# A change to a kernel

A Trainium2 kernel in Tile. Each change is traced through the code before it is run; then its result is given, and at the end why.

## The inputs

From the reference program:

~~~python
kernel_name = 'mk_gps_d1_gnn_r16_cd2c35'
~~~

The reference program's inputs, by name, type and shape:

~~~text
x: float32 [625, 1024]
src: int32 [20000]
dst: int32 [20000]
L0_gnn_W_self0: float32 [1024, 1024]
L0_gnn_W_neigh0: float32 [1024, 1024]
L0_gnn_b0: float32 [1024]
L0_gnn_W_self1: float32 [1024, 1024]
L0_gnn_W_neigh1: float32 [1024, 1024]
L0_gnn_b1: float32 [1024]
L0_mix_Wq: float32 [1024, 1024]
L0_mix_Wk: float32 [1024, 1024]
L0_mix_Wv: float32 [1024, 1024]
L0_mix_Wo: float32 [1024, 1024]
L0_mix_bo: float32 [1024]
L0_ffn_router_w: float32 [1024, 8]
L0_ffn_w1: float32 [8, 1024, 1024]
L0_ffn_w2: float32 [8, 1024, 1024]
L0_ffn_shared_gate_up: float32 [1024, 2048]
L0_ffn_shared_down: float32 [1024, 1024]
L0_ffn_shared_gate_w: float32 [1024, 1]
~~~

## The kernel

This version passes the check below.

~~~python
from contextlib import ExitStack
import concourse.bass as bass
import concourse.tile as tile
from concourse import mybir
from concourse.bass import ds
from concourse._compat import with_exitstack
from concourse.masks import make_identity
F32 = mybir.dt.float32
F32R = mybir.dt.float32r
F16 = mybir.dt.float16
BF16 = mybir.dt.bfloat16
I32 = mybir.dt.int32
U32 = mybir.dt.uint32
AF = mybir.ActivationFunctionType
ALU = mybir.AluOpType
AX = mybir.AxisListType
N = 625
T = 125
NT = N // T
NP = N + 1
D = 1024
KT = D // 128
E = 20000
SUB = 5
NSUB = E // (T * SUB)
GS = 6
HW = 313
NE = 8
CAP = 256
OVB = 6
ROWS = NE * CAP + OVB * 128
PARTS = ((0, 314), (314, 312))
EPS = 1e-5
MAGIC = 1.5 * 2.0 ** 23
@with_exitstack
def gps_layer(ctx: ExitStack, tc: tile.TileContext, x, src, dst,
              ws0, wn0, b0, ws1, wn1, b1, wq, wk, wv, wo, bo,
              router_w, w1, w2, sgu, sdown, sgw, out):
    nc = tc.nc
    const = ctx.enter_context(tc.tile_pool(name="const", bufs=1))
    big = ctx.enter_context(tc.tile_pool(name="big", bufs=6))
    wts = ctx.enter_context(tc.tile_pool(name="wts", bufs=3))
    tmp = ctx.enter_context(tc.tile_pool(name="tmp", bufs=3))
    small = ctx.enter_context(tc.tile_pool(name="small", bufs=4))
    psum = ctx.enter_context(tc.tile_pool(name="psum", bufs=8, space=bass.MemoryType.PSUM))
    dram = ctx.enter_context(tc.tile_pool(name="dram", bufs=1, space=bass.MemoryType.DRAM))
    def slot_t(name, dt=F32R):
        t = big.tile([128, KT, NP], dt, name=name, tag="big")
        return t
    def slot_n(name, dt=F32):
        t = big.tile([128, NT, D], dt, name=name, tag="big")
        return t
    def bank(name="ps"):
        return psum.tile([128, 512], F32, name=name, tag="ps")
    def split(srcap, hi, lo, eng=None):
        nc.scalar.copy(hi, srcap)
        (eng or nc.vector).tensor_sub(lo, srcap, hi.bitcast(F32))
    class Stream:
        def __init__(self, ahead, pool=wts, tag="wraw", pair=None):
            self.pool, self.tag, self.pair, self.ready = pool, tag, pair, []
            self.todo, self.loaded, self.ahead, self.raw = [], 0, ahead, {}
            self.used = 0
            self.stop = None
        def add(self, ap):
            self.todo.append(ap)
        def load(self, upto):
            while self.loaded < min(upto, len(self.todo), self.stop or upto):
                ap = self.todo[self.loaded]
                r = self.pool.tile([128, D], F32, name="wraw", tag=self.tag)
                v = r.rearrange("p (a b) -> p a b", b=ap.shape[2])
                nc.sync.dma_start(v, ap)
                self.raw[self.loaded] = r
                self.loaded += 1
        def next(self, eng=None):
            if self.ready:
                return self.ready.pop(0)
            i = self.used
            self.used += 1
            self.load(max(i + self.ahead, i + 1))
            ap = self.todo[i]
            r = self.raw.pop(i)
            if self.pair is not None:
                hi, lo = self.pair[:, i % 2, 0, :], self.pair[:, i % 2, 1, :]
            else:
                hi = wts.tile([128, D], F32R, name="whi", tag="whi")
                lo = wts.tile([128, D], F32R, name="wlo", tag="wlo")
            split(r, hi, lo, eng)
            b = ap.shape[2]
            return (hi.rearrange("p (a b) -> p a b", b=b), lo.rearrange("p (a b) -> p a b", b=b))
    st = Stream(3)
    def cols_ap(w, o):
        return w.rearrange("(k p) n -> p k n", p=128)[:, :, o * 128:(o + 1) * 128]
    def rows_ap(w, half, u):
        return w.rearrange("(k p) n -> p k n", p=128)[:, 2 * u:2 * u + 2, half * 512:(half + 1) * 512]
    def pair_aps(w):
        v = w.rearrange("(k p) n -> p k n", p=128)
        return [v[:, 4 * g:4 * g + 4, q * 256:(q + 1) * 256] for q in range(4) for g in range(2)]
    def add_ws(w, base=0):
        for o in range(KT):
            st.add(cols_ap(w, base + o))
    def add_ts(w):
        for half in range(2):
            for u in range(4):
                st.add(rows_ap(w, half, u))
    add_ws(wk)
    add_ts(wq)
    add_ts(wv)
    add_ts(wo)
    add_ts(wn0)
    add_ws(ws0)
    add_ts(wn1)
    add_ts(ws1)
    for o in range(KT):
        st.add(cols_ap(sgu, o))
        st.add(cols_ap(sgu, KT + o))
    for e in range(NE):
        for a in pair_aps(w1[e]):
            st.add(a)
        add_ts(w2[e])
    st.stop = len(st.todo)
    add_ts(sdown)
    def ts_half(xh, xl, accs, first=True, last=True, step=None):
        for u in range(4):
            wh, wl = st.next()
            for t in range(NT):
                c = slice(t * T, (t + 1) * T)
                for k in range(2):
                    kt = 2 * u + k
                    f = first and kt == 0
                    s = last and kt == KT - 1
                    nc.tensor.matmul(accs[t][:T, :], xh[:, kt, c], wh[:, k, :], start=f, stop=False)
                    nc.tensor.matmul(accs[t][:T, :], xh[:, kt, c], wl[:, k, :], start=False, stop=False)
                    nc.tensor.matmul(accs[t][:T, :], xl[:, kt, c], wh[:, k, :], start=False, stop=s)
            if step:
                step(u)
    def ws_tile(xh, xl, accs, parts, last=True, w=None, step=None):
        wh, wl = w or st.next()
        for kt in range(KT):
            for (c0, n), ps in zip(parts, accs):
                c = slice(c0, c0 + n)
                s = last and kt == KT - 1
                nc.tensor.matmul(ps[:, :n], wh[:, kt, :], xh[:, kt, c], start=kt == 0, stop=False)
                nc.tensor.matmul(ps[:, :n], wh[:, kt, :], xl[:, kt, c], start=False, stop=False)
                nc.tensor.matmul(ps[:, :n], wl[:, kt, :], xh[:, kt, c], start=False, stop=s)
            if step:
                step()
    ident = const.tile([128, 128], F32, name="ident")
    make_identity(nc, ident)
    iota = const.tile([128, N], F16, name="iota")
    nc.gpsimd.iota(iota, pattern=[[1, N]], base=0, channel_multiplier=0,
                   allow_small_or_imprecise_dtypes=True)
    ones = const.tile([128, 128], F32, name="ones")
    nc.vector.memset(ones, 1.0)
    eps = const.tile([128, 1], F32, name="eps")
    nc.vector.memset(eps, EPS)
    mid = const.tile([128, 1], F32, name="mid")
    nc.vector.memset(mid, -2000.0 / 4096.0)
    edges = big.tile([128, 4, SUB * T], F32, name="edges", tag="big")
    ei = big.tile([128, 2, SUB * T], I32, name="ei", tag="big")
    nc.sync.dma_start(ei[:NSUB, 0, :], src.rearrange("(p c) -> p c", p=NSUB))
    nc.sync.dma_start(ei[:NSUB, 1, :], dst.rearrange("(p c) -> p c", p=NSUB))
    nc.vector.tensor_copy(edges[:NSUB, 0:2, :], ei[:NSUB])
    edt = const.tile([128, 2 * SUB, NSUB], F32, name="edt")
    sval = const.tile([128, SUB, NSUB], F32, name="sval")
    pse = bank("psed").rearrange("p (a b) -> p a b", b=NSUB)
    for i in range(2 * SUB):
        nc.tensor.transpose(pse[:T, i, :], edges[:NSUB, i // SUB, (i % SUB) * T:(i % SUB + 1) * T],
                            ident[:NSUB, :NSUB])
    nc.vector.tensor_copy(edt[:T], pse[:T, :2 * SUB, :])
    esrc, edst = edt[:T, :SUB, :], edt[:T, SUB:, :]
    nc.vector.tensor_scalar(sval[:T], esrc, float(HW), None, op0=ALU.is_ge)
    nc.vector.scalar_tensor_tensor(esrc, sval[:T], -float(HW), esrc, op0=ALU.mult, op1=ALU.add)
    nc.vector.tensor_scalar(sval[:T], sval[:T], 4095.0, 1.0, op0=ALU.mult, op1=ALU.add)
    ext = const.tile([32, 8], F32, name="ext")
    nc.vector.reduce_max(ext[:NSUB, 0:1], edges[:NSUB, 1, :], axis=AX.X)
    nc.vector.tensor_reduce(ext[:NSUB, 1:2], edges[:NSUB, 1, :], axis=AX.X, op=ALU.min)
    nc.vector.tensor_scalar(ext[:NSUB, 2:4], ext[:NSUB, 0:2], float(T), None, op0=ALU.is_ge)
    for j in range(2, NT):
        nc.vector.scalar_tensor_tensor(ext[:NSUB, 2:4], ext[:NSUB, 0:2], float(j * T), ext[:NSUB, 2:4],
                                       op0=ALU.is_ge, op1=ALU.add)
    nc.vector.tensor_tensor(ext[:NSUB, 4:5], ext[:NSUB, 2:3], ext[:NSUB, 3:4], op=ALU.not_equal)
    nc.vector.scalar_tensor_tensor(ext[:NSUB, 5:6], ext[:NSUB, 4:5], float(NT), ext[:NSUB, 2:3],
                                   op0=ALU.mult, op1=ALU.max)
    psl = bank("pssel")
    nc.tensor.transpose(psl[:1, :NSUB], ext[:NSUB, 5:6], ident[:NSUB, :NSUB])
    sel = const.tile([1, NSUB], I32, name="sel")
    nc.vector.tensor_copy(sel, psl[:1, :NSUB])
    zeros = const.tile([128, 128], F16, name="zeros")
    nc.vector.memset(zeros, 0.0)
    def layernorm(xt, yt):
        stt = small.tile([128, 2, 6], F32, name="bnst")
        for h in range(2):
            nc.vector.bn_stats(stt[:T, h, :], xt[:, h * 512:(h + 1) * 512])
        mv = small.tile([128, 2], F32, name="mv")
        nc.vector.bn_aggr(mv[:T], stt[:T])
        a = small.tile([128, 1], F32, name="lna")
        nc.vector.tensor_scalar(a[:T], mv[:T, 1:2], EPS, None, op0=ALU.add)
        y = small.tile([128, 1], F32, name="lny")
        nc.scalar.activation(y[:T], a[:T], AF.Sqrt)
        nc.vector.reciprocal(y[:T], y[:T])
        z = small.tile([128, 1], F32, name="lnz")
        nc.vector.scalar_tensor_tensor(z[:T], y[:T], y[:T, 0:1], a[:T], op0=ALU.mult, op1=ALU.mult)
        nc.vector.tensor_scalar(z[:T], z[:T], -0.5, 1.5, op0=ALU.mult, op1=ALU.add)
        nc.vector.tensor_mul(y[:T], y[:T], z[:T])
        nc.vector.tensor_scalar(yt, xt, mv[:T, 0:1], y[:T, 0:1], op0=ALU.subtract, op1=ALU.mult)
    def to_t(nat, t, hi, lo):
        for g in range(2):
            ps = bank("pst").rearrange("p (a b) -> p a b", b=128)
            for k in range(4):
                kt = 4 * g + k
                nc.tensor.transpose(ps[:, k, :T], nat[:, kt * 128:(kt + 1) * 128], ident[:T, :T])
            split(ps[:, :, :T], hi[:, 4 * g:4 * g + 4, t * T:(t + 1) * T],
                  lo[:, 4 * g:4 * g + 4, t * T:(t + 1) * T])
    def pad(*tiles):
        for t in tiles:
            nc.vector.memset(t[:, :, N:NP].bitcast(F32), 0.0)
    def recip(dsttile, a, scratch):
        nc.vector.reciprocal(dsttile, a)
        nc.vector.scalar_tensor_tensor(scratch, dsttile, -1.0, a, op0=ALU.mult, op1=ALU.mult)
        nc.vector.tensor_scalar(scratch, scratch, 2.0, None, op0=ALU.add)
        nc.vector.tensor_mul(dsttile, dsttile, scratch)
    at_ctx = ExitStack()
    atp = at_ctx.enter_context(tc.tile_pool(name="atp", bufs=1))
    ath = atp.tile([128, NT, NP], F32R, name="ath")
    atl = atp.tile([128, NT, NP], F32R, name="atl")
    araw = slot_n("araw")
    hotb = big.tile([128, 2 * SUB, N + HW], F16, name="hotb", tag="big")
    pa, counted = [], [None]
    def one_hots(u):
        for i in range(SUB):
            ohd, ohs = hotb[:T, u % 2 * SUB + i, :N], hotb[:T, u % 2 * SUB + i, N:]
            nc.vector.tensor_scalar(ohd, iota[:T], edst[:, i, u:u + 1], None, op0=ALU.is_equal)
            nc.vector.tensor_scalar(ohs, iota[:T, :HW], esrc[:, i, u:u + 1], sval[:T, i, u:u + 1],
                                    op0=ALU.is_equal, op1=ALU.mult)
    def count(u):
        if u % GS == 0:
            pa[:] = [bank("pa") for _ in range(NT)]
            for j in range(NT):
                nc.tensor.matmul(pa[j][:T, :HW], zeros[:T, :T], iota[:T, :HW], start=True, stop=False)
        v = nc.tensor.value_load(sel[0:1, u:u + 1], min_val=0, max_val=NT)
        for arm in tc.Switch({mybir.EngineType.PE: v}, NT + 1):
            for i in range(SUB):
                h = hotb[:T, u % 2 * SUB + i, :]
                for j in range(NT) if arm == NT else (arm,):
                    nc.tensor.matmul(pa[j][:T, :HW], h[:, j * T:(j + 1) * T], h[:, N:], start=False, stop=False)
        if u % GS == GS - 1 or u == NSUB - 1:
            for j in range(NT):
                nc.tensor.matmul(pa[j][:T, :HW], zeros[:T, :T], iota[:T, :HW], start=False, stop=True)
            for j in range(NT):
                ct = tmp.tile([128, 2, HW], F32, name="ct", tag="tmp")
                c1, c0 = ct[:T, 0, :], ct[:T, 1, :]
                nc.scalar.activation(c1, pa[j][:T, :HW], AF.Identity, bias=mid[:T], scale=2.0 ** -12)
                nc.vector.tensor_scalar(c1, c1, MAGIC, MAGIC, op0=ALU.add, op1=ALU.subtract)
                a0, a1 = araw[:T, j, :HW], araw[:T, j, HW:NP]
                if u < GS:
                    nc.vector.scalar_tensor_tensor(a0, c1, -4096.0, pa[j][:T, :HW], op0=ALU.mult, op1=ALU.add)
                    nc.gpsimd.tensor_copy(a1, c1)
                else:
                    nc.vector.scalar_tensor_tensor(c0, c1, -4096.0, pa[j][:T, :HW], op0=ALU.mult, op1=ALU.add)
                    nc.gpsimd.tensor_add(a0, a0, c0)
                    counted[0] = nc.gpsimd.tensor_add(a1, a1, c1)
    xnh, xnl = slot_t("xnh"), slot_t("xnl")
    pad(xnh, xnl)
    xts = big.tile([128, NT, D], F32, name="xts", tag="big")
    for t in range(NT):
        nc.sync.dma_start(xts[:T, t, :], x[t * T:(t + 1) * T, :])
    for t in range(NT):
        xt = xts[:, t, :]
        layernorm(xt[:T], xt[:T])
        to_t(xt[:T], t, xnh, xnl)
        if t == 0:
            one_hots(0)
    knat = slot_n("knat")
    ksum = const.tile([128, KT], F32, name="ksum")
    krs = const.tile([128, KT], F32, name="krs")
    kscr = const.tile([128, KT], F32, name="kscr")
    kqb = big.tile([128, 8, 640], F32, name="kqb", tag="big")
    def keys_back(o):
        ke = kqb[:, o % 3, :N]
        for t0, n in ((0, 3), (3, 2)):
            ps = bank("pskt").rearrange("p (a b) -> p a b", b=128)
            for t in range(n):
                nc.tensor.transpose(ps[:T, t, :], ke[:, (t0 + t) * T:(t0 + t + 1) * T], ident)
            nc.scalar.copy(knat[:T, t0:t0 + n, o * 128:(o + 1) * 128], ps[:T, :n, :])
    def keys_exp(o):
        ke = kqb[:, o % 3, :N]
        mx = small.tile([128, 2], F32, name="mx")
        nc.vector.reduce_max(mx[:, 0:1], ke, axis=AX.X)
        nc.vector.tensor_scalar(mx[:, 1:2], mx[:, 0:1], -1.0, None, op0=ALU.mult)
        nc.scalar.activation(ke, ke, AF.Exp, bias=mx[:, 1:2], accum_out=ksum[:, o:o + 1])
    wk_now, kps = [None, None], [None]
    def keys_step(s):
        o, i, h = s // 4, s // 2 % 2, s % 2
        if i == 0 and h == 0:
            wk_now[0] = wk_now[1] or st.next()
        if i == 1 and h == 0 and o < KT - 1:
            wk_now[1] = st.next(nc.gpsimd)
        if h == 0:
            kps[0] = bank("psk")
        wh, wl = wk_now[0]
        c0, n = PARTS[i]
        c, ps = slice(c0, c0 + n), kps[0]
        for kt in range(4 * h, 4 * h + 4):
            nc.tensor.matmul(ps[:, :n], wh[:, kt, :], xnh[:, kt, c], start=kt == 0, stop=False)
            nc.tensor.matmul(ps[:, :n], wh[:, kt, :], xnl[:, kt, c], start=False, stop=False)
            nc.tensor.matmul(ps[:, :n], wl[:, kt, :], xnh[:, kt, c], start=False, stop=kt == KT - 1)
        if h == 1:
            n = min(n, N - c0)
            nc.scalar.copy(kqb[:, o % 3, c0:c0 + n], ps[:, :n])
    for u in range(NSUB):
        if u + 1 < NSUB:
            one_hots(u + 1)
        if u >= 2 and (u - 2) % 4 == 3:
            keys_exp((u - 2) // 4)
        if u >= 4 and (u - 4) % 4 == 3:
            keys_back((u - 4) // 4)
        keys_step(u)
        count(u)
    keys_exp(KT - 1)
    def mean_counts():
        for j in range(NT):
            dg = small.tile([128, 4], F32, name="dg")
            nc.vector.reduce_sum(dg[:T, 0:1], araw[:T, j, :N], axis=AX.X)
            nc.vector.tensor_scalar(dg[:T, 1:2], dg[:T, 0:1], 1.0, None, op0=ALU.max)
            recip(dg[:T, 2:3], dg[:T, 1:2], dg[:T, 3:4])
            nc.vector.tensor_scalar(araw[:T, j, :N], araw[:T, j, :N], dg[:T, 2:3], None, op0=ALU.mult)
    def adjacency():
        for j in range(NT):
            for s0, n in ((0, 3), (3, 2)):
                ps = bank("psat").rearrange("p (a b) -> p a b", b=128)
                for s in range(n):
                    nc.tensor.transpose(ps[:T, s, :T], araw[:T, j, (s0 + s) * T:(s0 + s + 1) * T], ident[:T, :T])
                c = slice(j * T, (j + 1) * T)
                split(ps[:T, :n, :T], ath[:T, s0:s0 + n, c], atl[:T, s0:s0 + n, c])
        for a in (ath, atl):
            nc.vector.memset(a[:T, :, N:NP].bitcast(F32), 0.0)
    xsd = dram.tile([ROWS, D], F32, name="xsd")
    ysd = dram.tile([ROWS, D], F32, name="ysd")
    zt = const.tile([128, 256], F32, name="zt")
    nc.gpsimd.memset(zt, 0.0)
    zrows = [(xsd, r) for r in range(0, ROWS, 256)] + [(ysd, r) for r in range(NE * CAP, ROWS, 256)]
    with tc.issue_after(counted[0].ins):
        for buf, r in zrows:
            nc.gpsimd.dma_start(buf[r:r + 256, :].rearrange("(p a) (c d) -> p (a c) d", p=128, d=256),
                                zt[:, None, :].to_broadcast([128, 8, 256]))
    qt = slot_t("qt", F32)
    def queries_back(half, t, q):
        qf = q.rearrange("p h d -> p (h d)")
        pt = bank("psqt").rearrange("p (a b) -> p a b", b=128)
        for k in range(4):
            nc.tensor.transpose(pt[:, k, :T], qf[:T, k * 128:(k + 1) * 128], ident[:T, :T])
        nc.scalar.copy(qt[:, 4 * half:4 * half + 4, t * T:(t + 1) * T], pt[:, :, :T])
    def queries(half, accs):
        for t in range(NT):
            ps = accs[t][:T, :].rearrange("p (h d) -> p h d", d=64)
            q = kqb[:, 3 + t, :512].rearrange("p (h d) -> p h d", d=64)
            qm = small.tile([128, 3, 8], F32, name="qm")
            nc.vector.reduce_max(qm[:T, 0, :], ps, axis=AX.X)
            nc.vector.tensor_tensor(q[:T], ps, qm[:T, 0, :, None].to_broadcast([T, 8, 64]), op=ALU.subtract)
            nc.scalar.activation(q[:T], q[:T], AF.Exp)
            nc.vector.reduce_sum(qm[:T, 0, :], q[:T], axis=AX.X)
            recip(qm[:T, 1, :], qm[:T, 0, :], qm[:T, 2, :])
            nc.vector.tensor_tensor(q[:T], q[:T], qm[:T, 1, :, None].to_broadcast([T, 8, 64]), op=ALU.mult)
            yield half, t, q
    accs = [bank("psq") for _ in range(NT)]
    ts_half(xnh, xnl, accs, step=lambda u: keys_back(KT - 1) if u == 1 else None)
    back = iter(list(queries(0, accs)))
    accs = [bank("psq") for _ in range(NT)]
    ts_half(xnh, xnl, accs, step=lambda u: [queries_back(*a) for a in (next(back, None), next(back, None)) if a])
    back = iter(list(queries(1, accs)))
    mean_counts()
    vnat = slot_n("vnat")
    for half in range(2):
        accs = [bank("psv") for _ in range(NT)]
        ts_half(xnh, xnl, accs,
                step=lambda u: [queries_back(*a) for a in (next(back, None), next(back, None)) if a])
        if half == 0:
            adjacency()
        for t in range(NT):
            (nc.scalar.copy if t % 2 else nc.vector.tensor_copy)(
                vnat[:T, t, half * 512:(half + 1) * 512], accs[t][:T, :])
    recip(krs, ksum, kscr)
    nc.vector.tensor_scalar(krs, krs, 0.125, None, op0=ALU.mult)
    cbd = const.tile([128, KT, 128], F32, name="cbd", tag="shared")
    nc.gpsimd.memset(cbd, 0.0)
    for o in range(KT):
        ps = bank("psc")
        for t in range(NT):
            c = slice(o * 128, (o + 1) * 128)
            nc.tensor.matmul(ps[:, :128], knat[:T, t, c], vnat[:T, t, c], start=t == 0, stop=t == NT - 1)
        for h in range(2):
            r = slice(h * 64, (h + 1) * 64)
            nc.vector.tensor_scalar(cbd[r, o, r], ps[r, r], krs[r, o:o + 1], None, op0=ALU.mult)
    aoh, aol = slot_t("aoh"), slot_t("aol")
    for o in range(KT):
        for c0, n in PARTS:
            n = min(n, N - c0)
            ps = bank("psa")
            nc.tensor.matmul(ps[:, :n], cbd[:, o, :], qt[:, o, c0:c0 + n], start=True, stop=True)
            split(ps[:, :n], aoh[:, o, c0:c0 + n], aol[:, o, c0:c0 + n])
    bsum = const.tile([128, D], F32, name="bsum", tag="shared")
    btmp = tmp.tile([128, D], F32, name="btmp", tag="tmp")
    nc.gpsimd.dma_start(bsum[:T], b1[None, :].to_broadcast([T, D]))
    nc.gpsimd.dma_start(btmp[:T], bo[None, :].to_broadcast([T, D]))
    nc.gpsimd.tensor_add(bsum[:T], bsum[:T], btmp[:T])
    accd = dram.tile([N, D], F32, name="accd")
    for half in range(2):
        hs = slice(half * 512, (half + 1) * 512)
        accs = [bank("pso") for _ in range(NT)]
        ts_half(aoh, aol, accs)
        for t in range(NT):
            xr = tmp.tile([128, 512], F32, name="xr", tag="tmp")
            nc.gpsimd.dma_start(xr[:T], x[t * T:(t + 1) * T, hs])
            nc.gpsimd.tensor_add(xr[:T], xr[:T], bsum[:T, hs])
            nc.vector.tensor_add(xr[:T], accs[t][:T, :], xr[:T])
            nc.gpsimd.dma_start(accd[t * T:(t + 1) * T, hs], xr[:T])
    b0n = const.tile([KT, 128], F32, name="b0n")
    nc.gpsimd.dma_start(b0n, b0.rearrange("(k p) -> k p", p=128))
    b0t = const.tile([128, KT], F32, name="b0t")
    psb = bank("psb")
    nc.tensor.transpose(psb[:, :KT], b0n, ident[:KT, :KT])
    nc.vector.tensor_copy(b0t, psb[:, :KT])
    def neighbours(xh, xl, gh, gl):
        for half in range(2):
            hs = slice(half * 512, (half + 1) * 512)
            accs = [bank("psg") for _ in range(NT)]
            ts_half(xh, xl, accs)
            for t in range(NT):
                split(accs[t][:T, :], gh[:T, t, hs], gl[:T, t, hs])
    g0h, g0l = slot_n("g0h", F32R), slot_n("g0l", F32R)
    neighbours(xnh, xnl, g0h, g0l)
    hth, htl = slot_t("hth"), slot_t("htl")
    pad(hth, htl)
    for o in range(KT):
        accs = [bank("psh") for _ in PARTS]
        ws_tile(xnh, xnl, accs, PARTS, last=False)
        fo = slice(o * 128, (o + 1) * 128)
        for (c0, n), ps in zip(PARTS, accs):
            c = slice(c0, c0 + n)
            for s in range(NT):
                nc.tensor.matmul(ps[:, :n], g0h[:T, s, fo], ath[:T, s, c], start=False, stop=False)
                nc.tensor.matmul(ps[:, :n], g0h[:T, s, fo], atl[:T, s, c], start=False, stop=False)
                nc.tensor.matmul(ps[:, :n], g0l[:T, s, fo], ath[:T, s, c], start=False, stop=s == NT - 1)
            n = min(n, N - c0)
            c = slice(c0, c0 + n)
            hr = tmp.tile([128, 314], F32, name="hr", tag="tmp")
            nc.scalar.activation(hr[:, :n], ps[:, :n], AF.Relu, bias=b0t[:, o:o + 1])
            split(hr[:, :n], hth[:, o, c], htl[:, o, c])
    g1h, g1l = slot_n("g1h", F32R), slot_n("g1l", F32R)
    neighbours(hth, htl, g1h, g1l)
    x2 = slot_n("x2")
    for half in range(2):
        hs = slice(half * 512, (half + 1) * 512)
        accs = [bank("psx") for _ in range(NT)]
        ts_half(hth, htl, accs, last=False)
        for t in range(NT):
            c = slice(t * T, (t + 1) * T)
            ps = accs[t][:T, :]
            for s in range(NT):
                nc.tensor.matmul(ps, ath[:T, s, c], g1h[:T, s, hs], start=False, stop=False)
                nc.tensor.matmul(ps, atl[:T, s, c], g1h[:T, s, hs], start=False, stop=False)
                nc.tensor.matmul(ps, ath[:T, s, c], g1l[:T, s, hs], start=False, stop=s == NT - 1)
            nc.gpsimd.dma_start(x2[:T, t, hs], accd[c, hs])
            nc.vector.tensor_add(x2[:T, t, hs], ps, x2[:T, t, hs])
    at_ctx.close()
    xfh, xfl = slot_t("xfh"), slot_t("xfl")
    pad(xfh, xfl)
    late = ctx.enter_context(tc.tile_pool(name="late", bufs=1))
    rwf = late.tile([128, KT, 10], F32, name="rwf")
    nc.gpsimd.memset(rwf, 0.0)
    nc.gpsimd.dma_start(rwf[:, :, 0:NE], router_w.rearrange("(k p) e -> p k e", p=128))
    nc.gpsimd.dma_start(rwf[:, :, NE:NE + 1], sgw.rearrange("(k p) e -> p k e", p=128))
    rwh = late.tile([128, KT, 10], F32R, name="rwh")
    rwl = late.tile([128, KT, 10], F32R, name="rwl")
    split(rwf, rwh, rwl)
    xfn = slot_n("xfn")
    sth = stl = None
    lgt = late.tile([16, NP], F32, name="lgt")
    def logits():
        for c0, n in PARTS:
            ps = bank("psr")
            c = slice(c0, c0 + n)
            for kt in range(KT):
                nc.tensor.matmul(ps[:10, :n], rwh[:, kt, :], xfh[:, kt, c], start=kt == 0, stop=False)
                nc.tensor.matmul(ps[:10, :n], rwh[:, kt, :], xfl[:, kt, c], start=False, stop=False)
                nc.tensor.matmul(ps[:10, :n], rwl[:, kt, :], xfh[:, kt, c], start=False, stop=kt == KT - 1)
            nc.vector.tensor_copy(lgt[:10, c], ps[:10, :n])
    SPARTS = ((0, 3 * T - 1), (3 * T - 1, NP - 3 * T + 1))
    def shared_mul(o, g, u):
        for i, (c0, n) in enumerate(SPARTS):
            n = min(n, N - c0)
            sx = tmp.tile([128, 3 * T], F32, name="sgt", tag="tmp")
            nc.scalar.activation(sx[:, :n], g[i][:, :n], AF.Silu)
            nc.vector.tensor_mul(sx[:, :n], sx[:, :n], u[i][:, :n])
            split(sx[:, :n], sth[:, o, c0:c0 + n], stl[:, o, c0:c0 + n])
    for t in range(NT):
        layernorm(x2[:T, t, :], xfn[:T, t, :])
        to_t(xfn[:T, t, :], t, xfh, xfl)
        if t == 2:
            wg, wu = st.next(), st.next()
            ga, up = [bank("psga")], [bank("psup")]
            ws_tile(xfh, xfl, ga, SPARTS[:1], w=wg)
            ws_tile(xfh, xfl, up, SPARTS[:1], w=wu)
    ga.append(bank("psga"))
    up.append(bank("psup"))
    ws_tile(xfh, xfl, ga[1:], SPARTS[1:], w=wg)
    ws_tile(xfh, xfl, up[1:], SPARTS[1:], w=wu)
    logits()
    sth, stl = slot_t("sth"), slot_t("stl")
    shared_mul(0, ga, up)
    it8 = late.tile([128, NE], F32, name="it8")
    nc.gpsimd.iota(it8, pattern=[[1, NE]], base=0, channel_multiplier=0,
                   allow_small_or_imprecise_dtypes=True)
    e256 = late.tile([128, NE], F32, name="e256")
    nc.vector.tensor_scalar(e256, it8, float(CAP), None, op0=ALU.mult)
    onesb = late.tile([128, 128], BF16, name="onesb")
    nc.vector.memset(onesb, 1.0)
    before = late.tile([128, 128], BF16, name="before")
    jp = late.tile([128, 128], F32, name="jp")
    nc.gpsimd.iota(jp, pattern=[[1, 128]], base=0, channel_multiplier=-1,
                   allow_small_or_imprecise_dtypes=True)
    nc.vector.tensor_scalar(before, jp, 0.0, None, op0=ALU.is_gt)
    def rt(name, *shape, dt=F32):
        return late.tile([128, *shape], dt, name=name)
    bc = lambda ap, n: ap[:, :, None].to_broadcast([T, NT, n])
    b8 = lambda ap: ap[:, None, :].to_broadcast([T, NT, NE])
    for o in range(1, KT):
        if o == 2:
            lg = rt("lg", NT, 10)
            pst = bank("pslt").rearrange("p (t e) -> p t e", e=32)
            for t in range(NT):
                nc.tensor.transpose(pst[:T, t, :10], lgt[:10, t * T:(t + 1) * T], ident[:10, :10])
            nc.vector.tensor_copy(lg[:T], pst[:T, :NT, :10])
            pm, pq, pscr = rt("pm", NT), rt("pq", NT), rt("pscr", NT)
            prob = rt("prob", NT, NE)
            nc.vector.reduce_max(pm[:T], lg[:T, :, :NE], axis=AX.X)
            nc.vector.tensor_tensor(prob[:T], lg[:T, :, :NE], bc(pm[:T], NE), op=ALU.subtract)
            nc.scalar.activation(prob[:T], prob[:T], AF.Exp)
            nc.vector.reduce_sum(pm[:T], prob[:T], axis=AX.X)
            recip(pq[:T], pm[:T], pscr[:T])
            nc.vector.tensor_tensor(prob[:T], prob[:T], bc(pq[:T], NE), op=ALU.mult)
            sg = rt("sg", NT)
            nc.scalar.activation(sg[:T], lg[:T, :, NE], AF.Sigmoid)
            top = rt("top", NT, 8)
            topi = rt("topi", NT, 8, dt=U32)
            for t in range(NT):
                nc.vector.max(top[:T, t, :], prob[:T, t, :])
                nc.vector.max_index(topi[:T, t, :], top[:T, t, :], prob[:T, t, :])
            tif = rt("tif", NT, 2)
            nc.vector.tensor_copy(tif[:T], topi[:T, :, 0:2])
            oh = [rt(f"oh{k}", NT, NE) for k in range(2)]
            for k in range(2):
                nc.vector.tensor_tensor(oh[k][:T], b8(it8[:T]), bc(tif[:T, :, k], NE), op=ALU.is_equal)
            hot = rt("hot", NT, NE, dt=BF16)
            nc.vector.tensor_add(hot[:T], oh[0][:T], oh[1][:T])
        if o == 3:
            psn = bank("psn").rearrange("p (t e) -> p t e", e=NE)
            for t in range(NT + 1):
                for s in range(min(t, NT)):
                    nc.tensor.matmul(psn[:, t, :] if t == NT else psn[:T, t, :],
                                     onesb[:T, :] if t == NT else onesb[:T, :T], hot[:T, s, :],
                                     start=s == 0, stop=t == NT and s == NT - 1)
                if t < NT:
                    nc.tensor.matmul(psn[:T, t, :], before[:T, :T], hot[:T, t, :], start=t == 0, stop=True)
            rk = rt("rk", NT + 1, NE)
            nc.vector.tensor_copy(rk[:T], psn[:T, :NT + 1, :])
            cnt = rk[:T, NT, :]
            ovn, ovt = rt("ovn", NE), rt("ovt", NE)
            nc.vector.tensor_scalar(ovn[:T], cnt, float(CAP), None, op0=ALU.is_gt)
            for m in range(1, 3):
                nc.vector.scalar_tensor_tensor(ovn[:T], cnt, float(CAP + 128 * m), ovn[:T], op0=ALU.is_gt, op1=ALU.add)
            ovb = rt("ovb", NE + 1)
            nc.vector.memset(ovb, 0.0)
            for e in range(NE):
                nc.vector.tensor_add(ovb[:T, e + 1:e + 2], ovb[:T, e:e + 1], ovn[:T, e:e + 1])
            nc.vector.tensor_scalar(ovt[:T], ovb[:T, :NE], 128.0, float(NE * CAP - CAP), op0=ALU.mult, op1=ALU.add)
            nc.vector.tensor_sub(ovt[:T], ovt[:T], e256[:T])
            sm, sl = rt("sm", NT, NE), rt("sl", NT, NE)
            nc.vector.tensor_scalar(sm[:T], rk[:T, :NT, :], float(CAP), None, op0=ALU.is_ge)
            nc.vector.tensor_tensor(sm[:T], sm[:T], b8(ovt[:T]), op=ALU.mult)
            nc.vector.tensor_add(sm[:T], sm[:T], rk[:T, :NT, :])
            nc.vector.tensor_tensor(sm[:T], sm[:T], b8(e256[:T]), op=ALU.add)
            slot = [rt(f"slot{k}", NT, dt=I32) for k in range(2)]
            slf = rt("slf", NT)
            for k in range(2):
                nc.vector.tensor_mul(sl[:T], sm[:T], oh[k][:T])
                nc.vector.reduce_sum(slf[:T], sl[:T], axis=AX.X)
                nc.vector.tensor_copy(slot[k][:T], slf[:T])
            oe, oi = rt("oe", OVB), rt("oi", OVB + 1, dt=I32)
            for j in range(OVB):
                nc.vector.tensor_scalar(ovn[:1], ovb[:1, 1:], float(j), None, op0=ALU.is_le)
                nc.vector.reduce_sum(oe[:1, j:j + 1], ovn[:1], axis=AX.X)
            nc.vector.tensor_scalar(oi[:1, :OVB], oe[:1], float(NE - 1), None, op0=ALU.min)
            nc.vector.tensor_copy(oi[:1, OVB:], ovb[:1, NE:])
            for t in range(NT):
                for k in range(2):
                    nc.gpsimd.indirect_dma_start(
                        out=xsd[:, :], out_offset=bass.IndirectOffsetOnAxis(ap=slot[k][:T, t:t + 1], axis=0),
                        in_=xfn[:T, t, :], in_offset=None)
        ga = [bank("psga") for _ in SPARTS]
        ws_tile(xfh, xfl, ga, SPARTS)
        up = [bank("psup") for _ in SPARTS]
        ws_tile(xfh, xfl, up, SPARTS)
        shared_mul(o, ga, up)
    def expert_load(row, blocks):
        xb = late.tile([128, 2, D], F32, name="xb")
        for b in range(blocks):
            nc.gpsimd.dma_start(xb[:, b, :], xsd[ds(row + b * 128, 128), :])
        return xb
    def expert_in(xb, blocks):
        xs = big.tile([128, 2, KT, 128 * blocks], F32R, name="xs", tag="big")
        for b in range(blocks):
            for g in range(2):
                ps = bank("psxt").rearrange("p (a b) -> p a b", b=128)
                for k in range(4):
                    nc.tensor.transpose(ps[:, k, :], xb[:, b, (4 * g + k) * 128:(4 * g + k + 1) * 128], ident)
                split(ps, xs[:, 0, 4 * g:4 * g + 4, b * 128:(b + 1) * 128],
                      xs[:, 1, 4 * g:4 * g + 4, b * 128:(b + 1) * 128])
        return xs
    def expert(row, blocks, xs, nxt, between=None):
        w = 128 * blocks
        he = big.tile([128, 2, KT, w], F32R, name="he", tag="big")
        for q in range(KT // 2):
            ps = [bank("pse") for _ in range(2)]
            for g in range(2):
                wh, wl = nxt()
                for a in range(2):
                    for k in range(4):
                        kt = 4 * g + k
                        c = slice(a * 128, (a + 1) * 128)
                        nc.tensor.matmul(ps[a][:, :w], wh[:, k, c], xs[:, 0, kt, :], start=kt == 0, stop=False)
                        nc.tensor.matmul(ps[a][:, :w], wh[:, k, c], xs[:, 1, kt, :], start=False, stop=False)
                        nc.tensor.matmul(ps[a][:, :w], wl[:, k, c], xs[:, 0, kt, :], start=False, stop=kt == KT - 1)
            s = tmp.tile([128, 2, w], F32, name="set", tag="tmp")
            for a in range(2):
                nc.scalar.activation(s[:, a, :], ps[a][:, :w], AF.Silu)
            split(s, he[:, 0, 2 * q:2 * q + 2, :], he[:, 1, 2 * q:2 * q + 2, :])
        r = between() if between else None
        for half in range(2):
            hs = slice(half * 512, (half + 1) * 512)
            accs = [bank("psy") for _ in range(blocks)]
            for u in range(4):
                wh, wl = nxt()
                for b in range(blocks):
                    c = slice(b * 128, (b + 1) * 128)
                    for k in range(2):
                        kt = 2 * u + k
                        nc.tensor.matmul(accs[b], he[:, 0, kt, c], wh[:, k, :], start=kt == 0, stop=False)
                        nc.tensor.matmul(accs[b], he[:, 0, kt, c], wl[:, k, :], start=False, stop=False)
                        nc.tensor.matmul(accs[b], he[:, 1, kt, c], wh[:, k, :], start=False, stop=kt == KT - 1)
            for b in range(blocks):
                y = tmp.tile([128, 512], F32, name="y", tag="tmp")
                nc.vector.tensor_copy(y, accs[b])
                nc.gpsimd.dma_start(ysd[ds(row + b * 128, 128), hs], y)
        return r
    xs = expert_in(expert_load(0, 2), 2)
    for e in range(NE):
        last = e == NE - 1
        xb = None if last else expert_load((e + 1) * CAP, 2)
        xs = expert(e * CAP, 2, xs, st.next, None if last else lambda: expert_in(xb, 2))
    st.stop = None
    st.load(st.used + 3)
    st.ready = [st.next(), st.next()]
    n_over = nc.values_load(oi[0:1, OVB:OVB + 1], min_val=0, max_val=OVB)
    with tc.For_i(0, n_over, 1) as j:
        ej = nc.values_load(oi[0:1, ds(j, 1)], min_val=0, max_val=NE - 1)
        row = NE * CAP + j * 128
        ovw = big.tile([128, 2, 2, D], F32R, name="ovw", tag="big")
        ov = Stream(1, tag="tmp", pool=tmp, pair=ovw)
        for a in pair_aps(w1[ds(ej, 1)].rearrange("e k n -> (e k) n")):
            ov.add(a)
        for half in range(2):
            for u in range(4):
                ov.add(rows_ap(w2[ds(ej, 1)].rearrange("e k n -> (e k) n"), half, u))
        expert(row, 1, expert_in(expert_load(row, 1), 1), ov.next)
    ys = [slot_n(f"ys{k}") for k in range(2)]
    for t in range(NT):
        for k in range(2):
            nc.gpsimd.indirect_dma_start(
                out=ys[k][:T, t, :], out_offset=None, in_=ysd[:, :],
                in_offset=bass.IndirectOffsetOnAxis(ap=slot[k][:T, t:t + 1], axis=0))
    for half in range(2):
        hs = slice(half * 512, (half + 1) * 512)
        accs = [bank("psz") for _ in range(NT)]
        ts_half(sth, stl, accs)
        for t in range(NT):
            o = x2[:T, t, hs]
            for k in range(2):
                nc.vector.scalar_tensor_tensor(o, ys[k][:T, t, hs], top[:T, t, k:k + 1], o, op0=ALU.mult, op1=ALU.add)
            nc.vector.scalar_tensor_tensor(o, accs[t][:T, :], sg[:T, t:t + 1], o, op0=ALU.mult, op1=ALU.add)
            nc.sync.dma_start(out[t * T:(t + 1) * T, hs], o)
_INS = ['x', 'src', 'dst', 'L0_gnn_W_self0', 'L0_gnn_W_neigh0', 'L0_gnn_b0', 'L0_gnn_W_self1',
        'L0_gnn_W_neigh1', 'L0_gnn_b1', 'L0_mix_Wq', 'L0_mix_Wk', 'L0_mix_Wv', 'L0_mix_Wo', 'L0_mix_bo',
        'L0_ffn_router_w', 'L0_ffn_w1', 'L0_ffn_w2', 'L0_ffn_shared_gate_up', 'L0_ffn_shared_down',
        'L0_ffn_shared_gate_w']
_OUTS = [((N, D), 'float32')]
def kernel(**inputs):
    import numpy as _np
    import concourse.bacc as _bacc
    import concourse.tile as _tile
    from concourse import mybir as _mybir
    from concourse.bass_utils import run_bass_kernel_spmd as _run
    nc = _bacc.Bacc("TRN2", target_bir_lowering=False, num_devices=1)
    arrays, args = {}, []
    for name in _INS:
        a = _np.ascontiguousarray(inputs[name])
        arrays[f"in_{name}_dram"] = a
        args.append(nc.dram_tensor(f"in_{name}_dram", a.shape, _mybir.dt.from_np(a.dtype), kind="ExternalInput").ap())
    for i, (shape, dtype) in enumerate(_OUTS):
        dt = _mybir.dt.from_np(_np.dtype(dtype))
        args.append(nc.dram_tensor(f"out_{i}_dram", shape, dt, kind="ExternalOutput").ap())
    with _tile.TileContext(nc) as tc:
        gps_layer(tc, *args)
    r = _run(nc, [arrays], core_ids=[0])
    got = tuple(r.results[0][f"out_{i}_dram"] for i in range(len(_OUTS)))
    return got[0]
~~~

## The check

Each version is built for the chip and then run in the instruction-level simulator with its race detector on. The run must end, and the outputs must be finite and agree with the reference within bounds. A version can fail by a data race, a semaphore race, a deadlock, NaN or inf, wrong values, a read of memory that it has not written, or a refusal by the build. The simulator fills memory that was never written with NaN and refuses most reads of bytes that still belong to an earlier tile. Tile gives a tile its slot at its first write; tiles of one tag take their slots in the order in which the code first writes them, while other ready work may be reordered; a deadlock over slots is found when the kernel is built.

## Change 1, to the kernel above

~~~diff
--- before.py
+++ after.py
@@ -24,6 +24,7 @@
 SUB = 5
 NSUB = E // (T * SUB)
 GS = 6
+NG = -(-NSUB // GS)
 HW = 313
 NE = 8
 CAP = 256
@@ -149,12 +150,55 @@
     iota = const.tile([128, N], F16, name="iota")
     nc.gpsimd.iota(iota, pattern=[[1, N]], base=0, channel_multiplier=0,
                    allow_small_or_imprecise_dtypes=True)
-    ones = const.tile([128, 128], F32, name="ones")
-    nc.vector.memset(ones, 1.0)
-    eps = const.tile([128, 1], F32, name="eps")
-    nc.vector.memset(eps, EPS)
     mid = const.tile([128, 1], F32, name="mid")
-    nc.vector.memset(mid, -2000.0 / 4096.0)
+    nc.gpsimd.memset(mid, MAGIC)
+    umid = const.tile([128, 1], F32, name="umid")
+    nc.gpsimd.memset(umid, -MAGIC)
+    def layernorm(xt, yt, eng=None):
+        stt = small.tile([128, 2, 6], F32, name="bnst")
+        for h in range(2):
+            nc.vector.bn_stats(stt[:T, h, :], xt[:, h * 512:(h + 1) * 512])
+        mv = small.tile([128, 2], F32, name="mv")
+        nc.vector.bn_aggr(mv[:T], stt[:T])
+        a = small.tile([128, 1], F32, name="lna")
+        nc.vector.tensor_scalar(a[:T], mv[:T, 1:2], EPS, None, op0=ALU.add)
+        y = small.tile([128, 1], F32, name="lny")
+        nc.scalar.activation(y[:T], a[:T], AF.Sqrt)
+        nc.vector.reciprocal(y[:T], y[:T])
+        z = small.tile([128, 1], F32, name="lnz")
+        nc.vector.scalar_tensor_tensor(z[:T], y[:T], y[:T, 0:1], a[:T], op0=ALU.mult, op1=ALU.mult)
+        nc.vector.tensor_scalar(z[:T], z[:T], -0.5, 1.5, op0=ALU.mult, op1=ALU.add)
+        nc.vector.tensor_mul(y[:T], y[:T], z[:T])
+        if eng is None:
+            nc.vector.tensor_scalar(yt, xt, mv[:T, 0:1], y[:T, 0:1], op0=ALU.subtract, op1=ALU.mult)
+        else:
+            nc.vector.scalar_tensor_tensor(z[:T], mv[:T, 0:1], -1.0, y[:T], op0=ALU.mult, op1=ALU.mult)
+            nc.scalar.activation(yt, xt, AF.Identity, bias=z[:T], scale=y[:T])
+    def to_t(nat, t, hi, lo):
+        for g in range(2):
+            ps = bank("pst").rearrange("p (a b) -> p a b", b=128)
+            for k in range(4):
+                kt = 4 * g + k
+                nc.tensor.transpose(ps[:, k, :T], nat[:, kt * 128:(kt + 1) * 128], ident[:T, :T])
+            split(ps[:, :, :T], hi[:, 4 * g:4 * g + 4, t * T:(t + 1) * T],
+                  lo[:, 4 * g:4 * g + 4, t * T:(t + 1) * T])
+    def pad(*tiles):
+        for t in tiles:
+            nc.vector.memset(t[:, :, N:NP].bitcast(F32), 0.0)
+    def recip(dsttile, a, scratch):
+        nc.vector.reciprocal(dsttile, a)
+        nc.vector.scalar_tensor_tensor(scratch, dsttile, -1.0, a, op0=ALU.mult, op1=ALU.mult)
+        nc.vector.tensor_scalar(scratch, scratch, 2.0, None, op0=ALU.add)
+        nc.vector.tensor_mul(dsttile, dsttile, scratch)
+    xnh, xnl = slot_t("xnh"), slot_t("xnl")
+    pad(xnh, xnl)
+    xts = big.tile([128, NT, D], F32, name="xts", tag="big")
+    for t in range(NT):
+        nc.sync.dma_start(xts[:T, t, :], x[t * T:(t + 1) * T, :])
+    def first_norm(t):
+        layernorm(xts[:T, t, :], xts[:T, t, :], nc.scalar)
+        to_t(xts[:T, t, :], t, xnh, xnl)
+    first_norm(0)
     edges = big.tile([128, 4, SUB * T], F32, name="edges", tag="big")
     ei = big.tile([128, 2, SUB * T], I32, name="ei", tag="big")
     nc.sync.dma_start(ei[:NSUB, 0, :], src.rearrange("(p c) -> p c", p=NSUB))
@@ -171,6 +215,10 @@
     nc.vector.tensor_scalar(sval[:T], esrc, float(HW), None, op0=ALU.is_ge)
     nc.vector.scalar_tensor_tensor(esrc, sval[:T], -float(HW), esrc, op0=ALU.mult, op1=ALU.add)
     nc.vector.tensor_scalar(sval[:T], sval[:T], 4095.0, 1.0, op0=ALU.mult, op1=ALU.add)
+    nsrc = const.tile([128, SUB, NSUB], F32, name="nsrc")
+    nval = const.tile([128, SUB, NSUB], F32, name="nval")
+    nc.gpsimd.tensor_scalar(nsrc[:T], esrc, -1.0, None, op0=ALU.mult)
+    nc.gpsimd.tensor_scalar(nval[:T], sval[:T], -1.0, None, op0=ALU.mult)
     ext = const.tile([32, 8], F32, name="ext")
     nc.vector.reduce_max(ext[:NSUB, 0:1], edges[:NSUB, 1, :], axis=AX.X)
     nc.vector.tensor_reduce(ext[:NSUB, 1:2], edges[:NSUB, 1, :], axis=AX.X, op=ALU.min)
@@ -186,39 +234,11 @@
     sel = const.tile([1, NSUB], I32, name="sel")
     nc.vector.tensor_copy(sel, psl[:1, :NSUB])
     zeros = const.tile([128, 128], F16, name="zeros")
-    nc.vector.memset(zeros, 0.0)
-    def layernorm(xt, yt):
-        stt = small.tile([128, 2, 6], F32, name="bnst")
-        for h in range(2):
-            nc.vector.bn_stats(stt[:T, h, :], xt[:, h * 512:(h + 1) * 512])
-        mv = small.tile([128, 2], F32, name="mv")
-        nc.vector.bn_aggr(mv[:T], stt[:T])
-        a = small.tile([128, 1], F32, name="lna")
-        nc.vector.tensor_scalar(a[:T], mv[:T, 1:2], EPS, None, op0=ALU.add)
-        y = small.tile([128, 1], F32, name="lny")
-        nc.scalar.activation(y[:T], a[:T], AF.Sqrt)
-        nc.vector.reciprocal(y[:T], y[:T])
-        z = small.tile([128, 1], F32, name="lnz")
-        nc.vector.scalar_tensor_tensor(z[:T], y[:T], y[:T, 0:1], a[:T], op0=ALU.mult, op1=ALU.mult)
-        nc.vector.tensor_scalar(z[:T], z[:T], -0.5, 1.5, op0=ALU.mult, op1=ALU.add)
-        nc.vector.tensor_mul(y[:T], y[:T], z[:T])
-        nc.vector.tensor_scalar(yt, xt, mv[:T, 0:1], y[:T, 0:1], op0=ALU.subtract, op1=ALU.mult)
-    def to_t(nat, t, hi, lo):
-        for g in range(2):
-            ps = bank("pst").rearrange("p (a b) -> p a b", b=128)
-            for k in range(4):
-                kt = 4 * g + k
-                nc.tensor.transpose(ps[:, k, :T], nat[:, kt * 128:(kt + 1) * 128], ident[:T, :T])
-            split(ps[:, :, :T], hi[:, 4 * g:4 * g + 4, t * T:(t + 1) * T],
-                  lo[:, 4 * g:4 * g + 4, t * T:(t + 1) * T])
-    def pad(*tiles):
-        for t in tiles:
-            nc.vector.memset(t[:, :, N:NP].bitcast(F32), 0.0)
-    def recip(dsttile, a, scratch):
-        nc.vector.reciprocal(dsttile, a)
-        nc.vector.scalar_tensor_tensor(scratch, dsttile, -1.0, a, op0=ALU.mult, op1=ALU.mult)
-        nc.vector.tensor_scalar(scratch, scratch, 2.0, None, op0=ALU.add)
-        nc.vector.tensor_mul(dsttile, dsttile, scratch)
+    start = const.tile([128, HW], F16, name="start")
+    nc.gpsimd.memset(zeros, 0.0)
+    nc.gpsimd.memset(start, -16.0)
+    onesh = const.tile([128, 128], F16, name="onesh")
+    nc.gpsimd.memset(onesh, 1.0)
     at_ctx = ExitStack()
     atp = at_ctx.enter_context(tc.tile_pool(name="atp", bufs=1))
     ath = atp.tile([128, NT, NP], F32R, name="ath")
@@ -230,13 +250,18 @@
         for i in range(SUB):
             ohd, ohs = hotb[:T, u % 2 * SUB + i, :N], hotb[:T, u % 2 * SUB + i, N:]
             nc.vector.tensor_scalar(ohd, iota[:T], edst[:, i, u:u + 1], None, op0=ALU.is_equal)
-            nc.vector.tensor_scalar(ohs, iota[:T, :HW], esrc[:, i, u:u + 1], sval[:T, i, u:u + 1],
-                                    op0=ALU.is_equal, op1=ALU.mult)
+            v = sval[:T, i, u:u + 1]
+            if i == 2 or (i == 4 and u % 2):
+                ab = small.tile([128, HW], F16, name="ab", bufs=2)
+                nc.scalar.activation(ab[:T], iota[:T, :HW], AF.Abs, bias=nsrc[:T, i, u:u + 1])
+                nc.scalar.activation(ohs, ab[:T], AF.Relu, bias=v, scale=nval[:T, i, u:u + 1])
+            else:
+                nc.vector.tensor_scalar(ohs, iota[:T, :HW], esrc[:, i, u:u + 1], v, op0=ALU.is_equal, op1=ALU.mult)
     def count(u):
         if u % GS == 0:
             pa[:] = [bank("pa") for _ in range(NT)]
             for j in range(NT):
-                nc.tensor.matmul(pa[j][:T, :HW], zeros[:T, :T], iota[:T, :HW], start=True, stop=False)
+                nc.tensor.matmul(pa[j][:T, :HW], onesh[:T, :T], start[:T], start=True, stop=False)
         v = nc.tensor.value_load(sel[0:1, u:u + 1], min_val=0, max_val=NT)
         for arm in tc.Switch({mybir.EngineType.PE: v}, NT + 1):
             for i in range(SUB):
@@ -250,25 +275,19 @@
                 ct = tmp.tile([128, 2, HW], F32, name="ct", tag="tmp")
                 c1, c0 = ct[:T, 0, :], ct[:T, 1, :]
                 nc.scalar.activation(c1, pa[j][:T, :HW], AF.Identity, bias=mid[:T], scale=2.0 ** -12)
-                nc.vector.tensor_scalar(c1, c1, MAGIC, MAGIC, op0=ALU.add, op1=ALU.subtract)
+                nc.scalar.activation(c1, c1, AF.Identity, bias=umid[:T])
                 a0, a1 = araw[:T, j, :HW], araw[:T, j, HW:NP]
                 if u < GS:
                     nc.vector.scalar_tensor_tensor(a0, c1, -4096.0, pa[j][:T, :HW], op0=ALU.mult, op1=ALU.add)
                     nc.gpsimd.tensor_copy(a1, c1)
+                    nc.gpsimd.tensor_scalar(a0, a0, 16.0 * T * NG, None, op0=ALU.add)
                 else:
                     nc.vector.scalar_tensor_tensor(c0, c1, -4096.0, pa[j][:T, :HW], op0=ALU.mult, op1=ALU.add)
                     nc.gpsimd.tensor_add(a0, a0, c0)
                     counted[0] = nc.gpsimd.tensor_add(a1, a1, c1)
-    xnh, xnl = slot_t("xnh"), slot_t("xnl")
-    pad(xnh, xnl)
-    xts = big.tile([128, NT, D], F32, name="xts", tag="big")
-    for t in range(NT):
-        nc.sync.dma_start(xts[:T, t, :], x[t * T:(t + 1) * T, :])
-    for t in range(NT):
-        xt = xts[:, t, :]
-        layernorm(xt[:T], xt[:T])
-        to_t(xt[:T], t, xnh, xnl)
-        if t == 0:
+    for t in range(1, NT):
+        first_norm(t)
+        if t == 2:
             one_hots(0)
     knat = slot_n("knat")
     ksum = const.tile([128, KT], F32, name="ksum")
@@ -288,16 +307,18 @@
         nc.vector.reduce_max(mx[:, 0:1], ke, axis=AX.X)
         nc.vector.tensor_scalar(mx[:, 1:2], mx[:, 0:1], -1.0, None, op0=ALU.mult)
         nc.scalar.activation(ke, ke, AF.Exp, bias=mx[:, 1:2], accum_out=ksum[:, o:o + 1])
-    wk_now, kps = [None, None], [None]
+    wks, kps = {}, [None]
     def keys_step(s):
         o, i, h = s // 4, s // 2 % 2, s % 2
-        if i == 0 and h == 0:
-            wk_now[0] = wk_now[1] or st.next()
-        if i == 1 and h == 0 and o < KT - 1:
-            wk_now[1] = st.next(nc.gpsimd)
+        if 2 <= s < 6:
+            o, i = (1, 0) if s < 4 else (0, 1)
+        if s == 0:
+            wks[0], wks[1] = st.next(), st.next(nc.gpsimd)
+        if i == 1 and h == 0 and 0 < o < KT - 1:
+            wks[o + 1] = st.next(nc.gpsimd)
         if h == 0:
             kps[0] = bank("psk")
-        wh, wl = wk_now[0]
+        wh, wl = wks[o]
         c0, n = PARTS[i]
         c, ps = slice(c0, c0 + n), kps[0]
         for kt in range(4 * h, 4 * h + 4):
@@ -310,10 +331,10 @@
     for u in range(NSUB):
         if u + 1 < NSUB:
             one_hots(u + 1)
-        if u >= 2 and (u - 2) % 4 == 3:
-            keys_exp((u - 2) // 4)
-        if u >= 4 and (u - 4) % 4 == 3:
-            keys_back((u - 4) // 4)
+        if u >= 6 and u % 4 == 2:
+            keys_exp((u - 6) // 4)
+        if u >= 8 and u % 4 == 0:
+            keys_back((u - 8) // 4)
         keys_step(u)
         count(u)
     keys_exp(KT - 1)
@@ -339,10 +360,12 @@
     zt = const.tile([128, 256], F32, name="zt")
     nc.gpsimd.memset(zt, 0.0)
     zrows = [(xsd, r) for r in range(0, ROWS, 256)] + [(ysd, r) for r in range(NE * CAP, ROWS, 256)]
-    with tc.issue_after(counted[0].ins):
-        for buf, r in zrows:
-            nc.gpsimd.dma_start(buf[r:r + 256, :].rearrange("(p a) (c d) -> p (a c) d", p=128, d=256),
-                                zt[:, None, :].to_broadcast([128, 8, 256]))
+    def fill(n):
+        for _ in range(n):
+            if zrows:
+                buf, r = zrows.pop(0)
+                nc.gpsimd.dma_start(buf[r:r + 256, :].rearrange("(p a) (c d) -> p (a c) d", p=128, d=256),
+                                    zt[:, None, :].to_broadcast([128, 8, 256]))
     qt = slot_t("qt", F32)
     def queries_back(half, t, q):
         qf = q.rearrange("p h d -> p (h d)")
@@ -363,7 +386,7 @@
             nc.vector.tensor_tensor(q[:T], q[:T], qm[:T, 1, :, None].to_broadcast([T, 8, 64]), op=ALU.mult)
             yield half, t, q
     accs = [bank("psq") for _ in range(NT)]
-    ts_half(xnh, xnl, accs, step=lambda u: keys_back(KT - 1) if u == 1 else None)
+    ts_half(xnh, xnl, accs, step=lambda u: keys_back(KT - 2 + u // 2) if u % 2 == 0 and u < 4 else None)
     back = iter(list(queries(0, accs)))
     accs = [bank("psq") for _ in range(NT)]
     ts_half(xnh, xnl, accs, step=lambda u: [queries_back(*a) for a in (next(back, None), next(back, None)) if a])
@@ -412,6 +435,7 @@
             xr = tmp.tile([128, 512], F32, name="xr", tag="tmp")
             nc.gpsimd.dma_start(xr[:T], x[t * T:(t + 1) * T, hs])
             nc.gpsimd.tensor_add(xr[:T], xr[:T], bsum[:T, hs])
+            fill(1)
             nc.vector.tensor_add(xr[:T], accs[t][:T, :], xr[:T])
             nc.gpsimd.dma_start(accd[t * T:(t + 1) * T, hs], xr[:T])
     b0n = const.tile([KT, 128], F32, name="b0n")
@@ -425,6 +449,7 @@
             hs = slice(half * 512, (half + 1) * 512)
             accs = [bank("psg") for _ in range(NT)]
             ts_half(xh, xl, accs)
+            fill(2)
             for t in range(NT):
                 split(accs[t][:T, :], gh[:T, t, hs], gl[:T, t, hs])
     g0h, g0l = slot_n("g0h", F32R), slot_n("g0l", F32R)
~~~

### Trace

1. Hunks in order.
 - Constant `NG = -(-NSUB // GS)`.
 - `ones` and `eps` go. `mid` becomes `MAGIC`, `umid` is added, and both are set on GpSimd. The helpers move up and `layernorm` gains `eng`. `xnh`, `xnl`, `xts` (tag "big") and `first_norm(0)` come before `edges`.
 - `nsrc` and `nval` are new const tiles [128,5,32], made on GpSimd.
 - `start` and `onesh` are new; `zeros` is set on GpSimd.
 - `one_hots` sends some columns through ScalarE with tile `ab` (`bufs=2`). The opening matmul of `count` is now `onesh` by `start`.
 - Rounding moves to ScalarE, with one GpSimd add on `a0`.
 - The normalization loop runs t=1..4.
 - `keys_step` is reordered through `wks`; the `keys_exp` and `keys_back` schedules shift.
 - The zero fills of `xsd` and `ysd` become `fill(n)`, called in the output-projection loop and in `neighbours`.

2. Removed names. `eps` and `ones` have no remaining reader: `layernorm` takes the Python `EPS`, and later code reads `onesb`. `mid` is read only in `count`. The tile `start` is read as `start[:T]`, and the `start=` keywords elsewhere do not resolve to it. Closed.

3. Space, per partition in bytes, rounded to 32.
 - const: ident 512, iota 1280, mid and umid 64, edt 1280, sval/nsrc/nval 1920, ext 32, sel 128, zeros 256, start 640, onesh 256, ksum/krs/kscr 96, zt 1024, shared 4096, b0n 512, b0t 32. Total 12128.
 - big: 6 × 20480 = 122880 (largest tile 5·1024·4).
 - wts: 3 tags × 3 × 4096 = 36864. tmp: 3 × 4096 = 12288.
 - small: bnst 64, qm 96, and six tiles of 32 make 352, times 4 = 1408; ab adds 2 × 640 = 1280.
 - atp: 2 × 12544 = 25088.
 - Sum: 211936. The Trainium skill's SBUF page gives 224 − 16 = about 208 KiB usable, so about 212,800, leaving about 900 bytes. `late` opens only after `at_ctx.close()`; `xb` 8192, `lgt` 2528 and many small tiles total well under 25088. It fits, narrowly.

4. Slots of "big". First writes in code order: xnh, xnl (pads), xts, ei, edges, hotb (`one_hots(0)` at t==2) fill six slots. Next is kqb at u=1, which needs a freed slot. `ei` dies after the copy to `edges`, and `edges` dies after the transposes and the `ext` reductions, all before the loop. araw at `count(5)` takes the other one. knat at u=8 takes xts's slot, freed after `first_norm(4)`. The live set is then xnh, xnl, hotb, kqb, araw, knat: six. qt comes after hotb's last read in `count(31)`. No wait points forward. Closed.

5. `first_norm`. On the scalar branch, `z` is rewritten as (mean·−1)·y, then `Identity` with bias z and scale y gives x·y − mean·y in place. z's earlier value was already consumed by `tensor_mul(y, y, z)`. Both [T,1] operands are fp32 in SBUF. The router's normalization passes no `eng`, so it keeps the VectorE form. `ident` is written before `first_norm(0)`. Rounding differs only at fp32 level.

6. Does the new offset give the right counts? The opening matmul sums 125 products of 1 and −16, exactly −2000 per element, with `start=True` clearing the group's bits. A group then holds lo + 4096·hi − 2000. At most 6·625 = 3750 edges enter, so magnitudes stay under 3750·4096 = 15.36M < 2^24: exact.
 - First ScalarE pass: scale 2^-12 is exact, and adding 12582912 rounds to an integer because the spacing there is 1. (lo−2000)/4096 lies between −0.489 and 0.428, so the integer is hi. c1 is F32, so MAGIC+hi is kept. The second pass subtracts MAGIC exactly.
 - a0 = pa − 4096·hi = lo − 2000 per group.
 - Groups end at u=5, 11, 17, 23, 29, 31: six. NG = ceil(32/6) = 6. The single addition in the `u < GS` arm is 16·125·6 = 12000 = 6·2000.
 The addition follows VectorE's write of a0, and Tile orders both it and the later accumulations. It touches SBUF only, so GpSimd's ban from PSUM is not met. Correct.

7. ScalarE one-hots. `nsrc` is computed after `esrc` is reduced by HW, and `nval` after `sval` becomes 1 or 4096, both on [:T]. `Abs(iota + nsrc)` is an integer up to 312, exact in fp16. `Relu(v − v·ab)` is v when ab=0, and at ab≥1 the argument is ≤0, giving 0. v = 4096 is exact in fp16. The columns are i=2, and i=4 at odd u; the else arm writes the rest, so every `ohs` block is written each u. `ab` has two slots, each freed by the Relu that follows it. The skill's ScalarE page allows per-partition [128,1] scale and bias and lists abs as filler in every table set. SBUF fp16 output is legal.

8. `keys_step` mapping. s=0,1 → (o0,i0); s=2,3 → (o1,i0); s=4,5 → (o0,i1); s=6,7 → (o1,i1); from s=8 the plain rule. `wks[0]` and `wks[1]` are fetched at s=0, `wks[2]` at s=6 (o=1), `wks[3]` at s=10, and `wks[7]` at s=26 (o=6). At s=30, o=7 is not < 7. Eight fetches match `add_ws(wk)`, so `wq` comes next in order.
 whi/wlo have three slots: 0, 1, 2 fit, and `wks[3]` at s=10 reuses slot 0, last read at s=5. h still alternates, so `kps` spans exactly one pair.

9. kqb rotation, o % 3. o=0 is complete at s=5, exp at u=6, back at u=8; o=3 first overwrites it at s=13. o=1: complete s=7, exp u=10, back u=12; o=4 writes at s=17. o=4: complete at s=19, exp u=22, back u=24; o=7 writes at s=29. o=6: complete s=27, exp u=30. o=7: complete s=31, exp after the loop.
 Backs inside the loop cover 0..5 (u=8..28). The first query half's step gives KT−2+0=6 at u=0 and 7 at u=2. All eight columns of knat are written, and all exps precede their transposes.

10. PSUM banks. `count` holds 5 of 8; psk takes one and pskt two: eight. At u=8, keys_back's two banks are evacuated by scalar copies independent of pa. In `ts_half`, 5 accs plus 2 pskt leave one. The old pa banks are read in `count(u)` before the next `pa` is written at u+1. No cycle.

11. Zero fills. zrows holds 2816/256 = 11 for xsd and 3 for ysd: 14. The projection loop calls `fill(1)` 10 times, and the first `neighbours` takes `fill(2)` twice: 14. Later calls find the list empty. All are traced before the scatter into xsd and before any ysd write, on DRAM tiles whose overlaps Tile tracks. `zt` is memset before the first fill. Dropping `issue_after` removes a scheduling edge only.

12. Weighing. Three points carry risk: the margin of about 900 bytes, the `bufs=2` keyword on `tile` (whose definition is not printed), and the −2000 offset. The offset closes on `16.0 * T * NG`. The riskiest new access is the early kqb reuse, closed by `u >= 8 and u % 4 == 0` against the write at s=13. No fault was found, so a pass is forecast.

Verdict before the run: it passes the check (chance of passing: 88 in 100).

### Result

The version passed the check.

## Why change 1 passed

A near version read memory that it had not written, or went out of bounds:

~~~text
RuntimeError: Attempt to read data for sbuf tensor kqb_314 (id: 58) accessed memory that's potentially conflicting with
  - ei_127 (line 203, id: 19)
~~~

From that version to this one:

~~~diff
--- before.py
+++ after.py
@@ -332,8 +332,8 @@
         if u + 1 < NSUB:
             one_hots(u + 1)
-        if u >= 2 and (u - 2) % 4 == 3:
-            keys_exp((u - 2) // 4)
-        if u >= 4 and (u - 4) % 4 == 3:
-            keys_back((u - 4) // 4)
+        if u >= 6 and u % 4 == 2:
+            keys_exp((u - 6) // 4)
+        if u >= 8 and u % 4 == 0:
+            keys_back((u - 8) // 4)
         keys_step(u)
         count(u)
@@ -387,5 +387,5 @@
             yield half, t, q
     accs = [bank("psq") for _ in range(NT)]
-    ts_half(xnh, xnl, accs, step=lambda u: keys_back(KT - 1) if u == 1 else None)
+    ts_half(xnh, xnl, accs, step=lambda u: keys_back(KT - 2 + u // 2) if u % 2 == 0 and u < 4 else None)
     back = iter(list(queries(0, accs)))
     accs = [bank("psq") for _ in range(NT)]
~~~

The fragile place is the first exponential over `kqb`. The new `o, i = (1, 0) if s < 4 else (0, 1)` splits key column block 0. `keys_step(1)` writes columns 0 to 313 of lane 0, and `keys_step(5)` writes columns 314 to 624. In each trip `keys_exp` is issued before `keys_step(u)`, so block 0 may be read from u=6 on. The new `if u >= 6 and u % 4 == 2:` calls `keys_exp(0)` at exactly u=6.

The near version kept `if u >= 2 and (u - 2) % 4 == 3:`, which calls `keys_exp(0)` at u=5. Its `nc.vector.reduce_max(mx[:, 0:1], ke, axis=AX.X)` covers all 625 columns while 311 are still unwritten. The message names a read of `kqb` conflicting with `ei`, the earlier "big" tile whose slot `kqb` took. The message does not name the instruction; this one is the first in the code to read `kqb`.

The rule comes from the check's text and the message: most reads of bytes not yet written by the new tile, which still belong to an earlier tile, are refused. The old timing was safe in the passing kernel because block 0 was complete at s=3. On a chip the near version would likely also leave raw keys in those columns, since the copy at s=5 follows the exponential (not run).

The trace in hindsight. Step 9 decided it: "o=0 is complete at s=5, exp at u=6" is the margin that the near version lacks. Step 4 rightly had `kqb` take a slot freed by `ei` or `edges`; the message shows `ei`.

Step 12 is false in calling "the early kqb reuse" the riskiest new access: lane 0 was already rewritten at s=13 in the kernel above, and `keys_back(0)` at u=8 does precede that write, but so would the old call. The old guard would call `keys_back(0)` at u=7, also before s=13 and after the exponential at u=6; the line that matters is `u >= 6 and u % 4 == 2` against the write at s=5.

Recounted and holding: 211936 bytes, about 900 spare, six groups with offset 12000, 14 fills, eight key weight fetches. The pass settles the doubts over space and the `bufs=2` keyword, which step 12 left open because the definition of `tile` is not printed.

To carry over. When a software-pipelined loop's producer order is permuted, recompute for each block the trip of its last partial write and check that every consumer is issued after it, including consumers placed earlier in the same trip.
